# A change to a kernel

A Trainium2 kernel in raw Bass. Each change is traced through the code before it is run; then its result is given, and at the end why.

## The inputs

From the reference program:

~~~python
kernel_name = 'mk_seq_postln_d2_jaxref_r8_927d2f'
~~~

The reference program's inputs, by name, type and shape:

~~~text
L0_attn_x: float32 [4, 512, 256]
L0_attn_wq: float32 [256, 2048]
L0_attn_w_down: float32 [256, 128]
L0_attn_w_up: float32 [128, 4096]
L0_attn_wo: float32 [2048, 256]
L0_ffn_W_router: float32 [256, 8]
L0_ffn_W_gate: float32 [256, 688]
L0_ffn_W_up: float32 [256, 688]
L0_ffn_W_down: float32 [688, 256]
L0_ffn_sA_gate: float32 [256, 8]
L0_ffn_sB_gate: float32 [8, 688]
L0_ffn_sA_up: float32 [256, 8]
L0_ffn_sB_up: float32 [8, 688]
L0_ffn_sA_down: float32 [688, 8]
L0_ffn_sB_down: float32 [8, 256]
L0_ffn_A_gate: float32 [8, 256, 8]
L0_ffn_B_gate: float32 [8, 8, 688]
L0_ffn_A_up: float32 [8, 256, 8]
L0_ffn_B_up: float32 [8, 8, 688]
L0_ffn_A_down: float32 [8, 688, 8]
L0_ffn_B_down: float32 [8, 8, 256]
L0_ffn_expert_bias: float32 [8]
L1_attn_Wq: float32 [256, 2048]
L1_attn_Wk: float32 [256, 2048]
L1_attn_Wv: float32 [256, 2048]
L1_attn_Wo: float32 [2048, 256]
L1_attn_bo: float32 [256]
L1_ffn_gate_w: float32 [64, 256]
L1_ffn_w_gate: float32 [64, 256, 176]
L1_ffn_w_up: float32 [64, 256, 176]
L1_ffn_w_down: float32 [64, 176, 256]
L1_ffn_sw_gate: float32 [256, 352]
L1_ffn_sw_up: float32 [256, 352]
L1_ffn_sw_down: float32 [352, 256]
~~~

## The kernel

This version passes the check below. Parts that the changes do not touch are left out, as marked.

~~~python
from contextlib import ExitStack
import numpy as np
import concourse.bass as bass
from concourse import mybir
ALU = mybir.AluOpType
ACT = mybir.ActivationFunctionType
AX_X = mybir.AxisListType.X
F32 = mybir.dt.float32
F32R = mybir.dt.float32r
BF16 = mybir.dt.bfloat16
U32 = mybir.dt.uint32
P = 128
BATCH, T, D = 4, 512, 256
# ... lines 14 to 16 left out
KD = D // P
HEADS, DH = 16, 128
PAIRS = HEADS // 2
STEPS = 2 * BATCH
EPS = 1e-5
F0, E0, R0 = 688, 8, 8
# ... lines 23 to 30 stand in the diff
ROW = D + E1
F1S = 352
F1T = [(0, 118), (118, 117), (235, 117)]
# ... lines 34 to 42 left out
HALVES = ((0, 0), (0, 1), (1, 0))
def program(nc, io, out):
    ctx = ExitStack()
    with ctx:
# ... lines 47 to 51 left out
        ps = ctx.enter_context(nc.psum_tensor("ps", [P, 8, 512], F32))
        BS, BA, BW, BO = 0, 2, 4, 7
        def place(name, kb, shape, dt=F32):
            with ExitStack() as stack:
                if kb:
                    stack.enter_context(nc.sbuf_tensor(name + "_below", [P, int(kb * 256)], F32))
                return stack.enter_context(nc.sbuf_tensor(name, shape, dt))
# ... lines 59 to 89 left out
        probs = [place(f"probs{i}", 154 + 5 * i, [P, 10 * P]) for i in range(2)]
        pT = place("pT", 164, [P, TPB - 1, T], F32R)
        pT_low = place("pT_low", 191, [P, TPB - 1, T], F32R)
# ... lines 93 to 108 stand in the diff
        hidT = place("hidT", 76, [M0, FT0, T])
        hid_low = place("hid_low", 76, [M0, FT0, T], F32R)
        hid_high = [place(f"hid_high{j}", at, [M0, 2, T], F32R) for j, at in enumerate((170, 186, 154))]
        haT = place("haT", 88, [NL, T])
        xa = place("xa", 90, [P, TPB, 2 * NL])
        ha = place("ha", 92.5, [P, TPB, NL])
# ... lines 115 to 131 left out
        CH = 4 * P
# ... lines 133 to 220 left out
        w0_hi, w0_lo, w0_first = wd_hi, wd_lo, 1
        dn_hi, dn_lo, dn_first = wd_hi, wd_lo, 7
# ... lines 223 to 270 left out
        qt_ready, qnhi_ready, qnlo_ready, kvohi_ready, kvolo_ready = (
            sem("qt_ready"), sem("qnhi_ready"), sem("qnlo_ready"), sem("kvohi_ready"), sem("kvolo_ready"))
# ... lines 273 to 281 stand in the diff
        logits_ready, sig_ready, xa_ready, xa_turned = sem("logits_ready"), sem("sig_ready"), sem("xa_ready"), sem("xa_turned")
        xahi_ready, xalo_ready = sem("xahi_ready"), sem("xalo_ready")
        gate_ready, gated_ready, hid_ready = sem("gate_ready"), sem("gated_ready"), sem("hid_ready")
# ... lines 285 to 294 left out
        x_dram = io["L0_attn_x"].rearrange("b (i p) d -> b p i d", p=P)
        out_dram = out.rearrange("b (i p) d -> b p i d", p=P)
        wq_dram = io["L0_attn_wq"].rearrange("(k p) n -> p k n", p=P)
        wup_dram = io["L0_attn_w_up"].rearrange("p (h w d) -> p h w d", w=2, d=DH)
        wo_dram = io["L0_attn_wo"].rearrange("(h p) n -> p h n", p=DH)
# ... lines 300 to 309 left out
        down_dram = io["L1_ffn_w_down"].rearrange("x (p k) n -> p x (k n)", k=2)
        def wait_rows(engine, b):
            engine.wait_ge(rows_stored[b], rows_stored_first[b] + (48 if b == 0 else 32))
# ... lines 313 to 319 stand in the diff
            return 4 if b else BA
        def logits_bank(b):
# ... lines 322 to 329 left out
        def _(sp):
# ... lines 331 to 339 left out
            sp.dma_start(rope[:], io["rope"].rearrange("w p t -> p w t")).then_inc(rope_loaded, 16)
            sp.dma_start(wv[:], wup_dram[:, :, 1, :]).then_inc(wvo_loaded, 16)
            sp.dma_start(wo[:], wo_dram).then_inc(wvo_loaded, 16)
# ... lines 343 to 354 stand in the diff
                    sp.dma_start(la_in[:, :, at:at + R0], io["L0_ffn_sA_" + name].rearrange("(k p) n -> p k n", p=P)).then_inc(la_loaded, 16)
# ... lines 356 to 362 stand in the diff
                sp.dma_start(dn[0:size, lo:hi, D:D + R0],
                             io["L0_ffn_sA_down"][inner, :].rearrange("(i p) n -> p i n", p=size)).then_inc(dn_loaded, 16)
                for i in range(lo, hi):
                    sp.dma_start(dn[0:size, i, D + R0:D + NL].rearrange("p (e r) -> p e r", r=R0),
                                 io["L0_ffn_A_down"][:, F0S[i][0]:F0S[i][0] + size, :].rearrange("e p r -> p e r")).then_inc(dn_loaded, 16)
            sp.dma_start(ebias[:], io["L0_ffn_expert_bias"].rearrange("(a e) -> a e", a=1).broadcast_to([P, E0])).then_inc(la_loaded, 16)
            w3 = {n: io["L1_attn_W" + n].rearrange("(k p) n -> p k n", p=P) for n in "qkv"}
            wo3_dram = io["L1_attn_Wo"].rearrange("(j p) n -> p j n", p=P)
            sp.wait_ge(roped, 4 * STEPS * PAIRS)
            load_small()
            sp.dma_start(bo_sb[:], io["L1_attn_bo"].rearrange("(a e) -> a e", a=1).broadcast_to([P, D])).then_inc(dn_loaded, 16)
            sp.wait_ge(acc_added, 4 * STEPS * PAIRS)
            sp.dma_start(ldn[0:R0, :], io["L0_ffn_sB_down"]).then_inc(dn_loaded, 16)
            sp.dma_start(ldn[R0:NL, :], io["L0_ffn_B_down"].rearrange("e r n -> (e r) n")).then_inc(dn_loaded, 16)
            def load_chunk(c):
                cols = bass.ds(c * CH, CH)
                wait_past(sp, wq3_ready, PPC * c)
                sp.dma_start(wq3_in[:], w3["q"][:, :, cols]).then_inc(wq3_loaded, 16)
                wait_past(sp, wv3_ready, c)
                sp.dma_start(wv3_in[:], w3["v"][:, :, cols]).then_inc(wv3_loaded, 16)
                sp.dma_start(wv_end[:], io["L1_attn_Wv"][D - 1:D, cols].broadcast_to([P, CH])).then_inc(wv3_loaded, 16)
# ... lines 384 to 386 left out
                sp.dma_start(wk3_in[:], w3["k"][:, :, cols]).then_inc(wk3_loaded, 16)
# ... lines 388 to 405 left out
            for w, name in enumerate(("gate", "up")):
                sp.dma_start(sw_in[:, :, w, :], io["L1_ffn_sw_" + name].rearrange("(k p) n -> p k n", p=P)).then_inc(sw_loaded, 16)
            sp.dma_start(gw_in[:], io["L1_ffn_gate_w"]).then_inc(sw_loaded, 16)
            sp.dma_start(swd[:, 0, :], io["L1_ffn_sw_down"][0:118, :]).then_inc(sw_loaded, 16)
            sp.dma_start(swd[0:117, 1:3, :], io["L1_ffn_sw_down"][118:352, :].rearrange("(i p) n -> p i n", p=117)).then_inc(sw_loaded, 16)
            load_key_sums(BLOCKS - 1, (BATCH - 1) % 2)
            def load_hidden(s):
                i = s % RING
                for w, name in enumerate(("gate", "up")):
                    sp.dma_start(eg[i][:, :, w, :, :].rearrange("p x k n -> p x (k n)"),
                                 io["L1_ffn_w_" + name].rearrange("x (p k) n -> p x (k n)", k=2)[:, 4 * s:4 * s + 4, :]).then_inc(e_loaded[i], 16)
            def load_down(s):
                i = s % RING
                for lo, hi in ((0, 80), (80, IH)):
                    sp.dma_start(ed[i][lo:hi].rearrange("p x k n -> p x (k n)"),
                                 down_dram[lo:hi, 4 * s:4 * s + 4, :]).then_inc(e_loaded[i], 16)
# ... lines 422 to 449 left out
            for lo in (0, TPB // 2):
                hi = lo + TPB // 2
                sp.wait_ge(last_done, last_done_first + hi)
                sp.dma_start(out_dram[BATCH - 1][:, lo:hi, :], fin[:, (BATCH - 1) * TPB + lo:(BATCH - 1) * TPB + hi, :]).then_inc(stored, 16)
            sp.wait_ge(stored, 16 * (BATCH + 1))
        @block.gpsimd
        def _(pool):
# ... lines 457 to 481 left out
            def weights_rest(o, whole, hi, turned, ready, count, signal):
                pool.wait_ge(roped, 4 * turned)
                pool.wait_ge(ready, count)
                nc.gpsimd.tensor_tensor(o, whole, hi.bitcast(F32), ALU.subtract).then_inc(signal, 1)
# ... lines 486 to 514 left out
            def x2_rest(b):
                pool.wait_ge(x2hi_ready, b + 1)
                t = slice(b * TPB, b * TPB + TPB)
                nc.gpsimd.memset(x2[0][:, t, D - 1:D].bitcast(F32), 1.0).then_inc(x2_ones, 1)
                nc.gpsimd.memset(x2[1][:, t, D - 1:D].bitcast(F32), 0.0).then_inc(x2_ones, 1)
# ... lines 520 to 526 stand in the diff
                if m == 1:
# ... lines 528 to 539 stand in the diff
            root(3)
            x2_rest(0)
            pool.wait_ge(acc_added, 4 * STEPS * PAIRS)
            pool3_done = [0, 0]
            def halve(whole, hi, lo, ready, between=None):
# ... lines 545 to 547 left out
                nc.gpsimd.tensor_tensor(hi, whole, one.broadcast_to(list(whole.shape)), ALU.mult).then_inc(pool3, 1)
# ... lines 549 to 552 left out
                nc.gpsimd.tensor_tensor(lo, whole, hi.bitcast(F32), ALU.subtract).then_inc(ready, 1)
            def halve_wq3(p):
                j = slice(p * P, (p + 1) * P)
# ... lines 556 to 595 left out
            def root16(b, n):
                at = slice(b * TPB, b * TPB + TPB)
                pool.wait_ge(var_ready, n)
                nc.gpsimd.tensor_tensor(rstd16[:, at], vareps16[:, at], halfp[:], ALU.pow).then_inc(rstd_ready, 1)
            def chunk3(c, first, last):
                for b in range(BATCH):
                    n = c * BATCH + b
                    for i in range(TPB):
# ... lines 604 to 609 left out
                        nc.gpsimd.tensor_tensor(qk[:], q3[:], ksb[b % 2][:], ALU.mult).then_inc(qk_ready, 1)
# ... lines 611 to 670 left out
        def _(act):
            def copy(o, i):
                return nc.scalar.activation(o, i, ACT.Copy)
# ... lines 674 to 679 left out
            def x_halves(b):
                for k in range(KD):
                    act.wait_ge(x_turned, 2 * b + k + 1)
                    copy(xT[0][:, k, b * T:(b + 1) * T], ps[:, 2 * b + k, :]).then_inc(xhi_ready, 1)
            def c_halves(b):
                act.wait_ge(c_ready, b + 1)
                copy(cT[0][:, b * T:(b + 1) * T], ps[:, b, :]).then_inc(chi_ready, 1)
            def u_high(j):
                act.wait_ge(u_copied, 8 + j)
                copy(U_high[:, 2 * j:2 * j + 2, :], U[:, 2 * j:2 * j + 2, :]).then_inc(uhi_ready, 1)
            nc.scalar.dma_start(wd_in[:], io["L0_attn_w_down"].rearrange("(k p) n -> p k n", p=P)).then_inc(wd_loaded, 16)
            act.wait_ge(consts_ready, 5)
            copy(identr[:], ident[:]).then_inc(consts_ready, 1)
            x_halves(0)
            act.wait_ge(wd_loaded, 16)
            copy(wd[0][:], wd_in[:]).then_inc(wd_hi, 1)
# ... lines 696 to 703 left out
            for b in range(BATCH):
                act.wait_ge(c_turned, b + 1)
                copy(c_tok[0][:, b, :, :], ps[:, 4 + b, 0:(TPB - 1) * P].rearrange("p (i l) -> p i l", i=TPB - 1))
                copy(c_end[:, b, :], ps[:, 4 + b, (TPB - 1) * P:T]).then_inc(ctok_ready, 1)
            for j in range(4):
                act.wait_ge(wv_turned, j + 1)
                copy(wvT[:, 4 * j:4 * j + 4, :], ps[:, (0, 1, 4, 5)[j], :].rearrange("p (i l) -> p i l", i=4)).then_inc(wvT_ready, 1)
            for j in range(8):
                act.wait_ge(u_ready, j + 1)
                copy(U[:, 2 * j:2 * j + 2, :], ps[:, (6, 7, 0, 1, 4, 5, 6, 7)[j], :].rearrange("p (i l) -> p i l", i=2)).then_inc(u_copied, 1)
            u_high(0)
            def x1_halves(b):
                for k in range(KD):
                    act.wait_ge(x1_turned, b * KD + (k + 1))
                    copy(x1T[b % 2][0][:, k, :], ps[:, x1_bank(b) + k, :]).then_inc(x1hi_ready, 1)
            def step(g, n, first, last):
# ... lines 720 to 732 left out
                if not start:
                    act.wait_ge(pv_done, s)
                    copy(oT_high[:], ps[:, BO, :]).then_inc(ot_copied, 1)
# ... lines 736 to 747 left out
                copy(pT[:, 1, P:2 * P], ps[:, BW + 2, 2 * P:3 * P]).then_inc(pt_copied, 1)
                act.wait_ge(transposed, 3 * s + 2)
                copy(pT[:, :, 2 * P:3 * P], ps[:, BW, 0:3 * P].rearrange("p (k q) -> p k q", q=P)).then_inc(pt_copied, 1)
                act.wait_ge(transposed, 3 * s + 3)
                copy(pT[:, :, 3 * P:4 * P], ps[:, BW + 1, 0:3 * P].rearrange("p (k q) -> p k q", q=P)).then_inc(pt_copied, 1)
                copy(pT_end[:], ps[:, BW + 1, 3 * P:4 * P]).then_inc(pt_copied, 1)
# ... lines 754 to 769 left out
            def scores0(b):
                act.wait_ge(logits_ready, b + 1)
                if b == 0:
                    act.wait_ge(w0_lo, w0_first + 3)
                bank = logits_bank(b)
                nc.scalar.activation(sig[:].rearrange("p (k i) e -> p k i e", k=2),
                                     ps[:, bank:bank + 2, 0:2 * NA].rearrange("p k (i c) -> p k i c", i=2)[:, :, :, 0:E0],
                                     ACT.Sigmoid).then_inc(sig_ready, 1)
            def xa_halves(b):
                for w in range(2):
                    act.wait_ge(xa_turned, b * 2 + (w + 1))
                    copy(xaT[0][:, w, :], ps[0:NL, xa_bank(b) + w, :]).then_inc(xahi_ready, 1)
            def x2_halves(b, bank):
                for k in range(KD):
                    act.wait_ge(x2_turned, b * KD + (k + 1))
                    copy(x2T[b][0][:, k, :], ps[:, bank + k, :]).then_inc(x2Thi_ready, 1)
            def x2_rows(b):
                act.wait_ge(x2_ready, b * TPB + TPB)
# ... lines 788 to 807 stand in the diff
                        dn_halves(m - 1)
                    if m == 4 and not last:
# ... lines 810 to 818 left out
                copy(haT[:], ps[0:NL, 6, :]).then_inc(haT_ready, 1)
# ... lines 820 to 825 left out
            copy(oT_high[:], ps[:, BO, :]).then_inc(ot_copied, 1)
# ... lines 827 to 831 left out
            def keys(n, p, bank=1):
# ... lines 833 to 835 left out
                relu(k3[0][:, p, :], ps[:, bank, :]).then_inc(khi_ready, 1)
            def grams(n, half):
                for k in (1, 0):
# ... lines 839 to 842 left out
                    copy(g3[:, k, :], ps[:, 2 + k, :]).then_inc(g_copied, 1)
# ... lines 844 to 846 left out
            def turned(u):
# ... lines 848 to 850 left out
                copy(qn3[0][:], ps[:, 4, :].rearrange("p (j t) -> p j t", j=PPC)).then_inc(qnhi_ready, 1)
            def x3_halves(b):
                for k in range(KD):
                    act.wait_ge(x3_turned, b * KD + (k + 1))
                    copy(x3T[b][0][:, k, :], ps[:, x3_bank(b, k), :]).then_inc(x3hi_ready, 1)
            def chunk3(c, first, last):
                for b in range(BATCH):
                    n = c * BATCH + b
                    for i in range(TPB):
# ... lines 860 to 869 left out
                        if i == 0:
# ... lines 871 to 873 left out
                            for h in range(2):
                                r = slice(64 * h, 64 * h + 64)
                                copy(kvT[0][r, :, r], ps[r, 2, :].rearrange("p (j e) -> p j e", j=PPC)[:, :, r]).then_inc(kvhi_ready, 1)
# ... lines 877 to 887 left out
                        if b == 3 and i == 2 and not last:
                            act.wait_ge(wo3_loaded, 16 * c + 32)
                            act.wait_ge(kvo_ready, 2 * n + 2)
                            copy(wo3[0][:], wo3_in[:]).then_inc(wo3_hi, 1)
                        if b == 3 and i == 3 and not last:
                            act.wait_ge(wq3_loaded, 16 * c + 32)
                            for k in range(KD):
                                copy(wq3[0][:, k, :], wq3_in[:, k, :]).then_inc(wq3_hi, 1)
                        if i == 2 and last and b == 3:
                            x3_halves(1)
                        if i == 3 and last and b == 2:
                            act.wait_ge(sw_loaded, 5 * 16)
                            act.wait_ge(gw_turned, 1)
                            copy(gwT[0][:], ps[:, 5, 0:KD * E1].rearrange("p (k e) -> p k e", k=KD)).then_inc(sw_hi, 1)
                            act.wait_ge(q_ready, (BLOCKS - 1) * TPB)
                            copy(sw[0][:], sw_in[:]).then_inc(sw_hi, 1)
# ... lines 904 to 930 left out
            def gate4(b, m):
                f, size = F1T[m]
# ... lines 933 to 965 left out
            def gate(s):
# ... lines 967 to 1007 left out
        def _(dve):
            def rest(o, whole, hi):
                return nc.vector.tensor_tensor(o, whole, hi.bitcast(F32), ALU.subtract)
# ... lines 1011 to 1083 left out
            def step(g, n, first, last):
# ... lines 1085 to 1106 left out
                if last:
# ... lines 1108 to 1110 left out
                    if n == 5:
                        dve.wait_ge(rstd_ready, 1)
                        nc.vector.scalar_tensor_tensor(out=shift1[:], in0=meanvar[:, :, 0], scalar=-1.0, in1=rstd[:],
                                                       op0=ALU.mult, op1=ALU.mult).then_inc(shift_ready, 1)
                    if n == 6:
                        x1_rests(0)
            def x1_rests(b):
                for k in range(KD):
                    dve.wait_ge(x1hi_ready, b * KD + (k + 1))
                    rest(x1T[b % 2][1][:, k, :], ps[:, x1_bank(b) + k, :], x1T[b % 2][0][:, k, :]).then_inc(x1lo_ready, 1)
            def add(s, n):
                b, hh = n // 2, n % 2
                dve.wait_ge(rinv_ready, s + 1)
                for j, i in enumerate(OUT_TILES):
# ... lines 1125 to 1128 left out
                    nc.vector.scalar_tensor_tensor(out=a, in0=ps[:, out_bank(i), (i % 2) * D:(i % 2 + 1) * D],
                                                   scalar=rinv[:, hh, i:i + 1], in1=a,
                                                   op0=ALU.mult, op1=ALU.add).then_inc(acc_added, 1)
# ... lines 1132 to 1140 left out
            def norm1(b, part):
                if part == 0:
                    statistics(tiles(b), None)
                if part == 1:
                    dve.wait_ge(rstd_ready, 2 * b)
                    dve.wait_ge(x1_turned, 2 * b)
                    for i, a in enumerate(tiles(b)):
                        nc.vector.tensor_scalar(x1s[:, i, :], a, meanvar[:, i, 0:1], rstd[:, i:i + 1],
                                                ALU.subtract, ALU.mult).then_inc(x1_ready, 1)
# ... lines 1150 to 1152 left out
            def route0(b):
                bank = logits_bank(b)
# ... lines 1155 to 1180 left out
                link(nc.vector.tensor_tensor(wnext[:, :, 1:1 + E0], picked[:],
                                             den[:].rearrange("p (i a) -> p i a", a=1).broadcast_to([P, TPB, E0]), ALU.mult))
                settle()
                for i in range(TPB):
                    w = wnext[:, i:i + 1, :].rearrange("p a (e r) -> p a e r", r=1).broadcast_to([P, 2, 1 + E0, R0])
                    nc.vector.tensor_tensor(
                        xa[:, i, :].rearrange("p (w e r) -> p w e r", w=2, r=R0),
                        ps[:, bank + i // 2, (i % 2) * NA + E0:(i % 2 + 1) * NA].rearrange("p (w e r) -> p w e r", w=2, r=R0),
                        w, ALU.mult).then_inc(xa_ready, 1)
            def take_weights():
                link(nc.vector.tensor_scalar(wexp[:], wnext[:], 1.0, None, ALU.mult))
            def xa_rests(b):
                for w in range(2):
                    dve.wait_ge(xahi_ready, b * 2 + (w + 1))
                    rest(xaT[1][:, w, :], ps[0:NL, xa_bank(b) + w, :], xaT[0][:, w, :]).then_inc(xalo_ready, 1)
            def x2_rests(b, bank):
                for k in range(KD):
                    dve.wait_ge(x2Thi_ready, b * KD + (k + 1))
                    rest(x2T[b][1][:, k, :], ps[:, bank + k, :], x2T[b][0][:, k, :]).then_inc(x2Tlo_ready, 1)
            def norm2(b):
                for i, a in enumerate(tiles(b)):
                    nc.vector.tensor_scalar(a, a, meanvar[:, i, 0:1], rstd[:, i:i + 1],
                                            ALU.subtract, ALU.mult).then_inc(x2_ready, 1)
# ... lines 1204 to 1206 left out
                return nc.vector.tensor_tensor(r, r, bo_sb[:].rearrange("p (a n) -> p a n", a=1).broadcast_to([P, TPB, D]), ALU.add)
            def hid_rest(b, m):
                size = F0S[m][1]
# ... lines 1210 to 1228 stand in the diff
                        dn_rest(m - 2)
                    if m < 3 and not last:
                        norm1(b + 1, m)
                    if m == 4 and not last:
                        x1_rests(b + 1)
# ... lines 1234 to 1240 stand in the diff
                    route0(b + 1)
                else:
                    x2_rests(1, 4)
                    link(add_bias(1))
                for i in range(TPB):
# ... lines 1246 to 1249 left out
                    nc.vector.tensor_tensor(ha[:, i, :].rearrange("p (e r) -> p e r", r=R0),
                                            ps[:, i, D:D + NL].rearrange("p (e r) -> p e r", r=R0),
                                            wexp[:, i, :].rearrange("p (e r) -> p e r", r=1).broadcast_to([P, 1 + E0, R0]),
                                            ALU.mult).then_inc(ha_ready, 1)
# ... lines 1254 to 1257 left out
                for i, a in enumerate(tiles(b)):
# ... lines 1259 to 1265 left out
            link(nc.vector.memset(wnext[:], 1.0 / R0))
            dve.wait_ge(w0_lo, w0_first + 4)
# ... lines 1268 to 1278 left out
            def keys(n, p, bank=1):
                dve.wait_ge(khi_ready, 4 * n + (p + 1))
                relu_rest(k3[1][:, p, :], ps[:, bank, :], k3[0][:, p, :]).then_inc(klo_ready, 1)
            def turned(u):
                dve.wait_ge(qnhi_ready, u + 1)
                rest(qn3[1][:], ps[:, 4, :].rearrange("p (j t) -> p j t", j=PPC), qn3[0][:]).then_inc(qnlo_ready, 1)
# ... lines 1285 to 1288 left out
            def statistics16(b, source, between=None):
# ... lines 1290 to 1297 left out
                at = slice(b * TPB, b * TPB + TPB)
                nc.vector.tensor_scalar(vareps16[:, at], meanvar16[:, at, 1], EPS, None, ALU.add).then_inc(var_ready, 1)
            def rows4(b):
                dve.wait_ge(rstd_ready, b + 9)
                for i in range(TPB):
                    t = b * TPB + i
                    nc.vector.tensor_scalar(rows[b][:, i, 0:D], acc[:, t, :], meanvar16[:, t, 0:1], rstd16[:, t:t + 1],
                                            ALU.subtract, ALU.mult).then_inc(x3_ready, 1)
            def x3_rests(b):
                for k in range(KD):
                    dve.wait_ge(x3hi_ready, b * KD + (k + 1))
                    rest(x3T[b][1][:, k, :], ps[:, x3_bank(b, k), :], x3T[b][0][:, k, :]).then_inc(x3lo_ready, 1)
# ... lines 1310 to 1313 left out
            def chunk3(c, first, last):
                for b in range(BATCH):
                    n = c * BATCH + b
                    for i in range(TPB):
# ... lines 1318 to 1336 left out
                        if i == 1:
                            for k in range(2):
                                dve.wait_ge(kvohi_ready, 2 * n + (k + 1))
                                at = slice(2 * k, 2 * k + 2)
                                rest(kvo[1][:, at, :], ps[:, 3 + 2 * k, :].rearrange("p (j n) -> p j n", j=2),
                                     kvo[0][:, at, :]).then_inc(kvolo_ready, 1)
# ... lines 1343 to 1391 left out
            def hidden4(b, m):
                f, size = F1T[m]
# ... lines 1394 to 1465 left out
            def match_slots(q):
                dve.wait_ge(idx_turned, q + 1)
                at = slice(4 * q, 4 * q + 4)
# ... lines 1469 to 1473 left out
            def find_repeats(h):
                at = slice(2 * h, 2 * h + 2)
# ... lines 1476 to 1565 left out
            def last_shift(b):
                dve.wait_ge(rstd_ready, 13 + b)
                at = slice(b * TPB, b * TPB + TPB)
# ... lines 1569 to 1584 left out
        def _(pe):
            def mm3(o, lhs, rhs, start, stop):
                for j, (a, c) in enumerate(HALVES):
                    last = pe.matmul(o, lhs(a), rhs(c), start=start and j == 0, stop=stop and j == 2)
                return last
# ... lines 1590 to 1699 left out
            def step(g, n, first, last_pair):
# ... lines 1701 to 1703 left out
                def scores(i):
                    if not (first and n == 0 and i < 2):
                        pe.wait_ge(probs_ready, 4 * s + i - 1)
                    bank = BS + i % 2
# ... lines 1708 to 1725 left out
                for i in range(TPB):
# ... lines 1727 to 1734 left out
                    bank = BW + (2, 2, 0, 1)[i]
                    for k in range(i + 1):
                        at = k if i != 1 else k + 1
# ... lines 1738 to 1748 left out
            def first_products(b):
# ... lines 1750 to 1752 left out
                for i in range(TPB):
                    for k in range(KD):
                        last = mm3(ps[:, logits_bank(b) + i // 2, (i % 2) * NA:(i % 2 + 1) * NA],
                                   lambda a: x1T[b % 2][a][:, k, i * P:(i + 1) * P], lambda c: la[c][:, k, :], k == 0, k == KD - 1)
                last.then_inc(logits_ready, 1)
            def turn_xa(b, which=(0, 1)):
                pe.wait_ge(xa_ready, b * TPB + TPB)
                pe.wait_ge(x1lo_ready, b * KD + KD)
                for w in which:
                    for i in range(TPB):
                        last = pe.transpose(ps[0:NL, xa_bank(b) + w, i * P:(i + 1) * P], xa[:, i, w * NL:(w + 1) * NL], ident[:])
                    last.then_inc(xa_turned, 1)
            def turn_x2(b, bank):
                pe.wait_ge(x2_ready, b * TPB + TPB)
                for k in range(KD):
                    for i in range(TPB):
                        last = pe.transpose(ps[:, bank + k, i * P:(i + 1) * P],
                                            acc[:, b * TPB + i, k * P:(k + 1) * P], ident[:])
# ... lines 1771 to 1786 stand in the diff
                    for w in range(2):
                        if not first:
                            pe.wait_ge(ffn_added, (b - 1) * TPB + 2 * w + m + 1)
                        if not (first and w):
                            base(m, w)
                if first:
                    project_out(STEPS * PAIRS - 1, PAIRS - 1, STEPS - 1)
                pe.wait_ge(xalo_ready, b * 2 + 2)
# ... lines 1795 to 1801 stand in the diff
                    if m == 4 and not last_one:
                        turn_x1(b + 1)
                    if m == 3 and last_one:
                        turn_x2(0, 4)
                if not last_one:
                    first_products(b + 1)
                else:
# ... lines 1809 to 1815 stand in the diff
                    if last_one and i == 2:
                        pe.wait_ge(x2Tlo_ready, 2 * KD)
                        turn_x2(2, 4)
                    t = slice(i * P, (i + 1) * P)
                    for m, (f, size) in enumerate(F0S):
                        rows_in = hid_high[m // 2][0:size, m % 2, t]
                        pe.matmul(ps[:, i, 0:D + NL], rows_in, dn_high[m // 3][0:size, m % 3, :], start=m == 0, stop=False)
                        pe.matmul(ps[:, i, 0:D + NL], rows_in, dn_low[0:size, m, :], start=False, stop=False)
                    if i == 0:
                        pe.wait_ge(hidlo_ready, hidlo_first + b * FT0 + FT0)
                    for m, (f, size) in enumerate(F0S):
                        last = pe.matmul(ps[:, i, 0:D + NL], hid_low[0:size, m, t], dn_high[m // 3][0:size, m % 3, :],
                                         start=False, stop=m == FT0 - 1)
                    last.then_inc(down_ready, 1)
                for i in range(TPB):
# ... lines 1831 to 1833 left out
                    last = pe.transpose(ps[0:NL, 6, i * P:(i + 1) * P], ha[:, i, :], ident[:])
# ... lines 1835 to 1838 left out
                for i in range(TPB):
                    pe.matmul(ps[:, i, 0:D], haT[:, i * P:(i + 1) * P], ldn[:], start=False, stop=True,
                              skip_group_check=True).then_inc(ffn_ready, 1)
            pe.wait_ge(w0_lo, w0_first + 3)
            first_products(0)
            pv_and(STEPS * PAIRS - 1, STEPS - 1)
            pe.wait_ge(w0_lo, w0_first + 3)
# ... lines 1846 to 1848 left out
            pe.wait_ge(w0_lo, w0_first + 6)
# ... lines 1850 to 1996 left out
            def gate_up4(b, m):
                f, size = F1T[m]
# ... lines 1999 to 2012 left out
            def turn_slots():
                pe.wait_ge(kept_ready, 1)
                pe.wait_ge(consts4, 3)
                for x in range(4):
                    last = pe.matmul(ps[32 * x:32 * x + 32, 3, 2 * P:2 * P + GROUPS], kept[:], lanes[:, x, :], start=True, stop=True,
                                     skip_group_check=True)
# ... lines 2019 to 2182 left out
def kernel(**inputs):
# ... lines 2184 to 2186 left out
    arrays, io = {}, {}
    for name in _INS + ["rope"]:
        a = rope_tables() if name == "rope" else np.ascontiguousarray(inputs[name])
        arrays[f"in_{name}_dram"] = a
        io[name] = nc.dram_tensor(f"in_{name}_dram", a.shape, mybir.dt.from_np(a.dtype), kind="ExternalInput").ap()
# ... lines 2192 to 2194 left out
~~~

## The check

Each version is built for the chip and then run in the instruction-level simulator with its race detector on. The run must end, and the outputs must be finite and agree with the reference within bounds. A version can fail by a data race, a semaphore race, a deadlock, NaN or inf, wrong values, a read of memory that it has not written, or a refusal by the build. The simulator fills memory that was never written with NaN and refuses most reads of bytes that still belong to an earlier tile.

## Change 1, to the kernel above

~~~diff
--- before.py
+++ after.py
@@ -23,8 +23,9 @@
 NL = (1 + E0) * R0
 NA = E0 + 2 * NL
 FT0 = 6
-F0S = [(i * 115, 115) for i in range(4)] + [(460, 114), (574, 114)]
-M0 = 115
+F0S = [(i * 128, 128) for i in range(4)] + [(512, 112), (624, 64)]
+M0 = 128
+LB = 2 * F0 + F0S[-1][1]
 E1, I1, CAP, TOP1 = 64, 176, 32, 6
 IH = I1 // 2
 GROUPS = E1 * CAP // P
@@ -93,16 +94,16 @@
         pT_end = place("pT_end", 207, [P, P])
         oT_high = place("oT_high", 172, [P, T], F32R)
         oT_low = place("oT_low", 197, [P, T], F32R)
-        gu_in = place("gu_in", 89, [P, KD, 2, F0])
-        lb_in = place("lb_in", 137, [NL, 2, F0])
+        gu_in = place("gu_in", 89, [P, KD, 2 * F0])
+        lb_in = place("lb_in", 137, [NL, LB])
         dn = place("dn", 174, [M0, FT0, D + NL])
         la_in = place("la_in", 143, [P, KD, NA])
         dn_low = place("dn_low", 191, [M0, FT0, D + NL], F32R)
         dn_high = [place(f"dn_high{j}", at, [M0, FT0 // 2, D + NL], F32R) for j, at in enumerate((198.6875, 150))]
         ldn = place("ldn", 140, [NL, D])
-        gu = [place(f"gu{h}", 20 + 11 * h, [P, KD, 2, F0], F32R) for h in range(2)]
-        lb = [place(f"lb{h}", 42 + 5.5 * h, [NL, 2, F0], F32R) for h in range(2)]
-        la = [place(f"la{h}", 53 + 1.25 * h, [P, KD, NA], F32R) for h in range(2)]
+        gu = [place(f"gu{h}", 20 + 11 * h, [P, KD, 2 * F0], F32R) for h in range(2)]
+        lb = [place(f"lb{h}", 42 + 5.625 * h, [NL, LB], F32R) for h in range(2)]
+        la = [place(f"la{h}", 53.25 + 1.25 * h, [P, KD, NA], F32R) for h in range(2)]
         x1T = [[place(f"x1T{i}{h}", at + 4 * h, [P, KD, T], F32R) for h in range(2)] for i, at in enumerate((60, 102))]
         xaT = [place(f"xaT{h}", 56 + 12 * h, [NL, 2, T], F32R) for h in range(2)]
         gated = [place(f"gated{h}", 72 + 2 * h, [M0, T]) for h in range(2)]
@@ -273,9 +274,9 @@
         out3_ready, added3 = sem("out3_ready"), sem("added3")
         gu_loaded, lb_loaded, la_loaded, dn_loaded = sem("gu_loaded"), sem("lb_loaded"), sem("la_loaded"), sem("dn_loaded")
         e_loaded = x_in + [gu_loaded, lb_loaded]
-        e_loaded_first = (16, 16, 16, 16, 32, 64)
+        e_loaded_first = (16, 16, 16, 16, 48, 96)
         rows_stored = [sem("rows_stored"), rope_loaded, la_loaded, dn_loaded]
-        rows_stored_first = (0, 16, 16 * 8, 16 * 13)
+        rows_stored_first = (0, 16, 16 * 8, 16 * 15)
         dchain = sem("dchain")
         var_ready, rstd_ready = sem("var_ready"), sem("rstd_ready")
         x1_ready, x1_turned, x1hi_ready, x1lo_ready = sem("x1_ready"), sem("x1_turned"), sem("x1hi_ready"), sem("x1lo_ready")
@@ -313,7 +314,7 @@
         def wait_gathered(engine, quarters):
             for q in quarters:
                 engine.wait_ge(gathered[q], 16 * (GROUPS // 4))
-        w0_pieces = [([h[:, k, w, :] for h in gu], gu_in[:, k, w, :]) for w in (1, 0) for k in range(KD)]
+        w0_pieces = [([h[:, k, F0 * w:F0 * w + F0] for h in gu], gu_in[:, k, F0 * w:F0 * w + F0]) for w in (1, 0) for k in range(KD)]
         w0_pieces.insert(2, ([h[:] for h in la], la_in[:]))
         w0_pieces.append(([h[:] for h in lb], lb_in[:]))
         def x1_bank(b):
@@ -343,12 +344,18 @@
             with sp.Fori(1, PAIRS) as g:
                 load_pair(g)
             sp.wait_ge(out_ready, 2 * STEPS * (PAIRS - 2))
-            for w, name in enumerate(("gate", "up")):
-                sp.dma_start(gu_in[:, :, w, :], io["L0_ffn_W_" + name].rearrange("(k p) n -> p k n", p=P)).then_inc(gu_loaded, 16)
+            f, size = F0S[-1]
+            gate_dram, up_dram = (io["L0_ffn_W_" + name].rearrange("(k p) n -> p k n", p=P) for name in ("gate", "up"))
+            sp.dma_start(gu_in[:, :, 0:F0], gate_dram).then_inc(gu_loaded, 16)
+            sp.dma_start(gu_in[:, :, F0:F0 + size], up_dram[:, :, f:F0]).then_inc(gu_loaded, 16)
+            sp.dma_start(gu_in[:, :, F0 + size:2 * F0], up_dram[:, :, 0:f]).then_inc(gu_loaded, 16)
             def load_small():
                 for w, name in enumerate(("gate", "up")):
-                    sp.dma_start(lb_in[0:R0, w, :], io["L0_ffn_sB_" + name]).then_inc(lb_loaded, 16)
-                    sp.dma_start(lb_in[R0:NL, w, :], io["L0_ffn_B_" + name].rearrange("e r n -> (e r) n")).then_inc(lb_loaded, 16)
+                    for to, lo, hi in ((0, 0, F0),) if w == 0 else ((F0 + size, f, F0), (F0 + 2 * size, 0, f)):
+                        cols = slice(to, to + hi - lo)
+                        sp.dma_start(lb_in[0:R0, cols], io["L0_ffn_sB_" + name][:, lo:hi]).then_inc(lb_loaded, 16)
+                        sp.dma_start(lb_in[R0:NL, cols],
+                                     io["L0_ffn_B_" + name][:, :, lo:hi].rearrange("e r n -> (e r) n")).then_inc(lb_loaded, 16)
                 sp.dma_start(la_in[:, :, 0:E0], io["L0_ffn_W_router"].rearrange("(k p) n -> p k n", p=P)).then_inc(la_loaded, 16)
                 for w, name in enumerate(("gate", "up")):
                     at = E0 + w * NL
@@ -356,7 +363,7 @@
                     for k in range(KD):
                         sp.dma_start(la_in[:, k, at + R0:at + NL].rearrange("p (e r) -> p e r", r=R0),
                                      io["L0_ffn_A_" + name].rearrange("e (k p) r -> k p e r", p=P)[k]).then_inc(la_loaded, 16)
-            for lo, hi, size in ((0, 4, 115), (4, 6, 114)):
+            for lo, hi, size in ((0, 4, 128), (4, 5, 112), (5, 6, 64)):
                 inner = slice(F0S[lo][0], F0S[hi - 1][0] + size)
                 sp.dma_start(dn[0:size, lo:hi, 0:D],
                              io["L0_ffn_W_down"][inner, :].rearrange("(i p) n -> p i n", p=size)).then_inc(dn_loaded, 16)
@@ -520,7 +527,8 @@
                 nc.gpsimd.tensor_tensor(x2[1][:, t, 0:D - 1], acc[:, t, 0:D - 1], x2[0][:, t, 0:D - 1].bitcast(F32),
                                         ALU.subtract).then_inc(x2lo_ready, 1)
             pool.wait_ge(roped, 4 * PROJECTIONS)
-            pool.wait_ge(gu_loaded, 32)
+            pool.wait_ge(gu_loaded, 48)
+            nc.gpsimd.memset(lb_in[:, F0:F0 + F0S[-1][1]], 0.0).then_inc(w0_hi, 1)
             for m, (halves, whole) in enumerate(w0_pieces):
                 if m == 2:
                     pool.wait_ge(la_loaded, 8 * 16)
@@ -528,12 +536,12 @@
                     root(1)
                     pool.wait_ge(rstd_ready, 1)
                 if m == 5:
-                    pool.wait_ge(lb_loaded, 64)
+                    pool.wait_ge(lb_loaded, 96)
                 one = ones[0:whole.shape[0], :]
                 if len(whole.shape) == 3:
                     one = one.rearrange("p (a n) -> p a n", a=1)
                 nc.gpsimd.tensor_tensor(halves[0], whole, one.broadcast_to(list(whole.shape)), ALU.mult).then_inc(w0_hi, 1)
-                pool.wait_ge(w0_hi, w0_first + m + 1)
+                pool.wait_ge(w0_hi, w0_first + 1 + m + 1)
                 nc.gpsimd.tensor_tensor(halves[1], whole, halves[0].bitcast(F32), ALU.subtract).then_inc(w0_lo, 1)
             pool.wait_ge(w0_lo, w0_first + 6)
             root(2)
@@ -788,20 +796,22 @@
                 t = bass.ds(b * TPB, TPB)
                 copy(x2[0][:, t, 0:D - 1], acc[:, t, 0:D - 1]).then_inc(x2hi_ready, 1)
             def dn_halves(j):
-                act.wait_ge(dn_loaded, 13 * 16)
+                act.wait_ge(dn_loaded, 15 * 16)
                 if j:
                     act.wait_ge(acc_added, 4 * STEPS * PAIRS)
                 if j == 0:
                     copy(dn_high[0][:], dn[:, 0:3, :]).then_inc(dn_hi, 1)
                 else:
                     copy(dn_high[1][:, 0:1, :], dn[:, 3:4, :])
-                    copy(dn_high[1][0:114, 1:3, :], dn[0:114, 4:6, :]).then_inc(dn_hi, 1)
+                    copy(dn_high[1][0:112, 1:2, :], dn[0:112, 4:5, :])
+                    copy(dn_high[1][0:64, 2:3, :], dn[0:64, 5:6, :]).then_inc(dn_hi, 1)
             def ffn0(b, last):
                 for m, (f, size) in enumerate(F0S):
                     act.wait_ge(gate_ready, b * FT0 + (m + 1))
                     if m >= 2:
                         act.wait_ge(hid_ready, b * FT0 + (m - 1))
-                    nc.scalar.activation(gated[m % 2][0:size, :], ps[0:size, m % 2, :], ACT.Silu).then_inc(gated_ready, 1)
+                    o = gated[m % 2][0:size, :] if m < FT0 - 1 else gated[m % 2][64:64 + size, :]
+                    nc.scalar.activation(o, ps[0:size, m % 2, :], ACT.Silu).then_inc(gated_ready, 1)
                     act.wait_ge(hid_ready, b * FT0 + (m + 1))
                     copy(hid_high[m // 2][0:size, m % 2, :], hidT[0:size, m, :]).then_inc(hidhi_ready, 1)
                     if b == 0 and m in (1, 2):
@@ -1210,19 +1220,24 @@
                 dve.wait_ge(hidhi_ready, hidhi_first + b * FT0 + (m + 1))
                 rest(hid_low[0:size, m, :], hidT[0:size, m, :], hid_high[m // 2][0:size, m % 2, :]).then_inc(hidlo_ready, 1)
             def dn_rest(j):
-                dve.wait_ge(dn_hi, dn_first + j + 1)
+                dve.wait_ge(dn_hi, dn_first + 1 + j + 1)
                 if j == 0:
                     rest(dn_low[:, 0:3, :], dn[:, 0:3, :], dn_high[0][:]).then_inc(dn_lo, 1)
                 else:
                     rest(dn_low[:, 3:4, :], dn[:, 3:4, :], dn_high[1][:, 0:1, :])
-                    rest(dn_low[0:114, 4:6, :], dn[0:114, 4:6, :], dn_high[1][0:114, 1:3, :]).then_inc(dn_lo, 1)
+                    rest(dn_low[0:112, 4:5, :], dn[0:112, 4:5, :], dn_high[1][0:112, 1:2, :])
+                    rest(dn_low[0:64, 5:6, :], dn[0:64, 5:6, :], dn_high[1][0:64, 2:3, :]).then_inc(dn_lo, 1)
             def ffn0(b, last):
                 for m, (f, size) in enumerate(F0S):
                     dve.wait_ge(gated_ready, b * FT0 + (m + 1))
                     if m == 0 and not (isinstance(b, int) and b == 0):
                         wait_past(dve, down_ready, b * TPB)
-                    nc.vector.tensor_tensor(hidT[0:size, m, :], gated[m % 2][0:size, :], ps[0:size, 2 + m % 2, :],
-                                            ALU.mult).then_inc(hid_ready, 1)
+                    if m < FT0 - 1:
+                        nc.vector.tensor_tensor(hidT[0:size, m, :], gated[m % 2][0:size, :], ps[0:size, 2 + m % 2, :],
+                                                ALU.mult).then_inc(hid_ready, 1)
+                    else:
+                        nc.vector.tensor_tensor(hidT[0:size, m, :], gated[m % 2][64:64 + size, :], ps[64:64 + size, m % 2, :],
+                                                ALU.mult).then_inc(hid_ready, 1)
                     if m:
                         hid_rest(b, m - 1)
                     if b == 0 and m in (2, 3):
@@ -1234,7 +1249,7 @@
                     if m == 3 and last:
                         x2_rests(0, 4)
                     if m == 4 and last:
-                        dve.wait_ge(dn_loaded, 13 * 16)
+                        dve.wait_ge(dn_loaded, 15 * 16)
                         link(add_bias(0))
                 hid_rest(b, FT0 - 1)
                 if not last:
@@ -1771,16 +1786,24 @@
                     last.then_inc(x2_turned, 1)
             def base_products(b, m, w):
                 f, size = F0S[m]
+                if m == FT0 - 1:
+                    for k in range(KD):
+                        mm3(ps[:, m % 2, :], lambda a: gu[a][:, k, f:f + 2 * size], lambda c: x1T[b % 2][c][:, k, :], k == 0, False)
+                    return
+                at = f + w * (F0 + F0S[-1][1])
                 for k in range(KD):
-                    mm3(ps[0:size, 2 * w + m % 2, :], lambda a: gu[a][:, k, w, f:f + size],
+                    mm3(ps[0:size, 2 * w + m % 2, :], lambda a: gu[a][:, k, at:at + size],
                         lambda c: x1T[b % 2][c][:, k, :], k == 0, False)
             def ffn0(b, first, last_one):
                 def base(m, w):
                     base_products(b, m, w)
                 def lora(m, w):
                     f, size = F0S[m]
-                    last = mm3(ps[0:size, 2 * w + m % 2, :], lambda a: lb[a][:, w, f:f + size],
-                               lambda c: xaT[c][:, w, :], False, True)
+                    at, wide, bank = f + w * (F0 + 2 * F0S[-1][1]), size, 2 * w + m % 2
+                    if m == FT0 - 1:
+                        at, wide, bank = f + w * size, 2 * size, m % 2
+                    last = mm3(ps[0:wide, bank, :], lambda a: lb[a][:, at:at + wide],
+                               lambda c: xaT[c][:, w, :], False, w == 1 or m < FT0 - 1)
                     if w:
                         last.then_inc(gate_ready, 1)
                 for m in range(2):
@@ -1795,7 +1818,7 @@
                 for m in range(FT0):
                     if m >= 2:
                         pe.wait_ge(hid_ready, b * FT0 + (m - 1))
-                        for w in range(2):
+                        for w in range(2 if m < FT0 - 1 else 1):
                             base(m, w)
                     for w in range(2):
                         lora(m, w)
@@ -1809,7 +1832,7 @@
                     pe.wait_ge(x2Tlo_ready, KD)
                     turn_x2(1, 4)
                 if first:
-                    pe.wait_ge(dn_loaded, 13 * 16)
+                    pe.wait_ge(dn_loaded, 15 * 16)
                     pe.wait_ge(dn_lo, dn_first + 2)
                 pe.wait_ge(hidhi_ready, hidhi_first + b * FT0 + FT0)
                 for i in range(TPB):
~~~

### Trace

1. Hunks in order.
 - Constants: F0S becomes 4×128, 112, 64; M0=128; LB=1440.
 - Tiles: gu_in/gu flatten to [P,KD,1376]; lb_in/lb become [NL,1440]; lb1 moves to 47.625 and la to 53.25.
 - Semaphore bases: gu 48, lb 96, dn 15.
 - w0_pieces: new slices.
 - sp loads: gu in 3 DMAs, lb in 6, dn groups (0,4,128), (4,5,112), (5,6,64).
 - pool: a memset of lb_in that increments w0_hi; waits shifted by 1.
 - act: dn_halves in three copies on j=1; the last Silu writes partitions 64:128.
 - dve: dn_rest wait +1 and three rests; the last product reads partitions 64:128.
 - pe: tile 5 merges gate and up in bank 1; new column offsets; dn waits of 15*16.

2. Sizes. `F0S`: 0, 128, 256, 384, then 512+112=624, then 624+64=688=F0. No column is lost. NL=72, NA=152.

3. SBUF placement.
 - lb is 1440*4=5760 B=5.625 KiB: lb0 42 to 47.625, lb1 47.625 to 53.25.
 - la is 2*152*4=1216 B=1.1875 KiB: 53.25 to 54.4375 and 54.5 to 55.6875. xaT0 starts at 56.
 - gu is 10.75 KiB per half, ending at 41.75. No new overlap among these.
 - lb_in runs 137 to 142.625; la_in starts at 143.
 - The extra quarter KiB at la1's end could touch an earlier tile whose declaration is left out; that cannot be settled here.

4. Does ldn (140 to 141) destroy lb_in before the pool reads it? It covers lb_in columns 768 to 1023, read by piece 5. sp issues ldn after `sp.wait_ge(acc_added, 4 * STEPS * PAIRS)`. The last additions need `project_out(STEPS * PAIRS - 1, ...)`, which PE issues in ffn0 after `pe.wait_ge(w0_lo, w0_first + 6)`. So piece 5's second half has completed first. Closed.

5. gu columns. DMA layout: gate 0:688, up[624:688] at 688:752, up[0:624] at 752:1376.
 - m=0, w=1: `at = f + w * (F0 + 64)` = 752, up column 0.
 - m=4, w=1: 512+752=1264, ending at 1376.
 - m=5: 624:752 is 64 gate columns then 64 up columns.
 All correct. Pieces 0:688 and 688:1376 cover every column for both k.

6. lb columns. Gate 0:688, zeros 688:752, up tail 752:816, up[0:624] at 816:1440.
 - m=5, w=0: 624:752, gate tail plus zeros.
 - m=5, w=1: at=688, 688:816, zeros plus up tail.
 - m=0, w=1: 0+688+128=816. m=4: 1328:1440.
 With xaT gate, the up rows receive zero; with xaT up, the gate rows receive zero. Correct.

7. Python scope. load_small uses `f` and `size` from the sp function, and `for lo, hi, size in (... (5, 6, 64))` rebinds `size` before load_small() is called. Does the late binding spoil the columns? The last trip leaves size=64, equal to F0S[-1][1]; `f` stays 624 in the printed lines; `lo` and `hi` are local to load_small. Columns come out 752 and 816 as needed. Closed, by coincidence of values.

8. DMA counts. gu: 3*16=48, matching `pool.wait_ge(gu_loaded, 48)`. lb: (1+2)*2*16=96. dn: three groups of 2, plus 6 A loads, plus bo, plus two ldn =15. All three dn waits and rows_stored_first use 15. e_loaded_first has 48 and 96. Row slices: 0:512 as 4×128, 512:624, 624:688. For `[:, :, lo:hi]` the e step is R0 times the r step, so "(e r)" is still one step.

9. w0_hi counts. It is wd_hi: ACT's copy gives 1, the memset 2, piece 0 gives 3. The wait is w0_first+1+0+1=3. Piece 5 gives 8 and its wait is 1+1+5+1=8. dn_halves(0) gives 9; dn_rest(0) waits 7+1+0+1=9; j=1 gives and waits 10. w0_lo has no extra increment, so dn_lo's base of 7 stands. Can dn_halves' increment meet a pool wait early? dn_halves runs in ffn0(0), past PE's w0_lo+6, hence past all the pool waits. Closed.

10. The memset. It writes lb_in[:, 688:752], bytes 2752 to 3008, which no DMA column range touches. The Skill's GPSIMD page warns that consecutive Pool instructions do not order the cores; here piece 0's wait of 3 needs the memset's increment before piece 5 reads. Earlier owner of those bytes: the loads there wait roped 4*STEPS*PAIRS, the memset waits 4*PROJECTIONS. PROJECTIONS' definition is left out; if it is the same count the order is the same. That remains an unsettled point.

11. Tile 5 in PSUM. base(5) runs once, on ps[:, 1, :], after hid_ready b*6+4, so tile 3's Silu of bank 1 and product are finished. Tile 4 uses banks 0 and 2 meanwhile. start is set on k=0, j=0 over 128 partitions; lora w=0 has stop False, w=1 stop True and increments gate_ready. The stationary operand has 128 columns and one bank takes 512 fp32. Legal.

12. Silu for m=5 reads ps[0:64,1] and writes gated[1][64:128]; DVE then reads gated[1][64:128] and ps[64:128,1] and writes hidT[0:64,5]. Is the partition shift legal? The Skill's Vector page models the start quadrants of inputs and output separately, so differing starts are expressed; both inputs start at 64, one in SBUF and one in PSUM, within the one-PSUM-input limit. Its two-SBUF-input hang does not apply. ACT and DVE on bank 1 are ordered by gated_ready. Gate row r sits at 64+r, beside up row r. Correct.

13. Reuse. gated[1] at m=5 waits hid_ready of m=3; the next batch's m=1 follows ACT's own wait for hid_ready b*6+6. Down products in banks 0 to 3 wait for all hidhi_ready, so DVE's read of bank 1 is over. The next batch's bases still wait ffn_added.

14. Down weights. dn tiles 0 to 3 fill 128 partitions, tile 4 fills 112, tile 5 fills 64. dn_halves and dn_rest use exactly those partitions, and the matmuls use 0:size with m//3 and m%3. No unwritten row is read.

15. Weighing: every printed count, column and bank agrees. The riskiest access is DVE's product over the merged bank, closed by gated_ready following gate_ready. Residual risk is a race on the early memset at 137 KiB or on the shifted la, depending on left-out lines. The forecast is that the version passes.

Verdict before the run: it passes the check (chance of passing: 80 in 100).

### Result

The version passed the check.

## Why change 1 passed

A near version was refused by the build:

~~~text
AssertionError: matmul: the stationary operand (lhsT) lowers to [[2752, 128], [688, 2], [1, 64]], which must be a [K, M] pattern with exactly one free dimension (got 3 dims including the partition dim); slice or rearrange lhsT so its free dims merge (the compiler back end: "RHS AP can only have one free dimension")
  line 1815, in ffn0: base(m, w)
  line 1790, in base: base_products(b, m, w)
  line 1783, in base_products: mm3(ps[:, m % 2, :], lambda a: gu[a][:, k, :, f:f + size], lambda c: x1T[b % 2][c][:, k, :], k == 0, False)
  line 1595, in mm3: last = pe.matmul(o, lhs(a), rhs(c), start=start and j == 0, stop=stop and j == 2)
~~~

From that version to this one (the hunks that bear on the fault; 7 others are left out):

~~~diff
--- before.py
+++ after.py
@@ -94,6 +95,6 @@
         oT_high = place("oT_high", 172, [P, T], F32R)
         oT_low = place("oT_low", 197, [P, T], F32R)
-        gu_in = place("gu_in", 89, [P, KD, 2, F0])
-        lb_in = place("lb_in", 137, [NL, 2, F0])
+        gu_in = place("gu_in", 89, [P, KD, 2 * F0])
+        lb_in = place("lb_in", 137, [NL, LB])
         dn = place("dn", 174, [M0, FT0, D + NL])
         la_in = place("la_in", 143, [P, KD, NA])
@@ -101,7 +102,7 @@
         dn_high = [place(f"dn_high{j}", at, [M0, FT0 // 2, D + NL], F32R) for j, at in enumerate((198.6875, 150))]
         ldn = place("ldn", 140, [NL, D])
-        gu = [place(f"gu{h}", 20 + 11 * h, [P, KD, 2, F0], F32R) for h in range(2)]
-        lb = [place(f"lb{h}", 42 + 5.5 * h, [NL, 2, F0], F32R) for h in range(2)]
-        la = [place(f"la{h}", 53 + 1.25 * h, [P, KD, NA], F32R) for h in range(2)]
+        gu = [place(f"gu{h}", 20 + 11 * h, [P, KD, 2 * F0], F32R) for h in range(2)]
+        lb = [place(f"lb{h}", 42 + 5.625 * h, [NL, LB], F32R) for h in range(2)]
+        la = [place(f"la{h}", 53.25 + 1.25 * h, [P, KD, NA], F32R) for h in range(2)]
         x1T = [[place(f"x1T{i}{h}", at + 4 * h, [P, KD, T], F32R) for h in range(2)] for i, at in enumerate((60, 102))]
         xaT = [place(f"xaT{h}", 56 + 12 * h, [NL, 2, T], F32R) for h in range(2)]
@@ -344,10 +345,16 @@
                 load_pair(g)
             sp.wait_ge(out_ready, 2 * STEPS * (PAIRS - 2))
-            for w, name in enumerate(("gate", "up")):
-                sp.dma_start(gu_in[:, :, w, :], io["L0_ffn_W_" + name].rearrange("(k p) n -> p k n", p=P)).then_inc(gu_loaded, 16)
+            f, size = F0S[-1]
+            gate_dram, up_dram = (io["L0_ffn_W_" + name].rearrange("(k p) n -> p k n", p=P) for name in ("gate", "up"))
+            sp.dma_start(gu_in[:, :, 0:F0], gate_dram).then_inc(gu_loaded, 16)
+            sp.dma_start(gu_in[:, :, F0:F0 + size], up_dram[:, :, f:F0]).then_inc(gu_loaded, 16)
+            sp.dma_start(gu_in[:, :, F0 + size:2 * F0], up_dram[:, :, 0:f]).then_inc(gu_loaded, 16)
             def load_small():
                 for w, name in enumerate(("gate", "up")):
-                    sp.dma_start(lb_in[0:R0, w, :], io["L0_ffn_sB_" + name]).then_inc(lb_loaded, 16)
-                    sp.dma_start(lb_in[R0:NL, w, :], io["L0_ffn_B_" + name].rearrange("e r n -> (e r) n")).then_inc(lb_loaded, 16)
+                    for to, lo, hi in ((0, 0, F0),) if w == 0 else ((F0 + size, f, F0), (F0 + 2 * size, 0, f)):
+                        cols = slice(to, to + hi - lo)
+                        sp.dma_start(lb_in[0:R0, cols], io["L0_ffn_sB_" + name][:, lo:hi]).then_inc(lb_loaded, 16)
+                        sp.dma_start(lb_in[R0:NL, cols],
+                                     io["L0_ffn_B_" + name][:, :, lo:hi].rearrange("e r n -> (e r) n")).then_inc(lb_loaded, 16)
                 sp.dma_start(la_in[:, :, 0:E0], io["L0_ffn_W_router"].rearrange("(k p) n -> p k n", p=P)).then_inc(la_loaded, 16)
                 for w, name in enumerate(("gate", "up")):
@@ -1781,8 +1789,9 @@
                 if m == FT0 - 1:
                     for k in range(KD):
-                        mm3(ps[:, m % 2, :], lambda a: gu[a][:, k, :, f:f + size], lambda c: x1T[b % 2][c][:, k, :], k == 0, False)
+                        mm3(ps[:, m % 2, :], lambda a: gu[a][:, k, f:f + 2 * size], lambda c: x1T[b % 2][c][:, k, :], k == 0, False)
                     return
+                at = f + w * (F0 + F0S[-1][1])
                 for k in range(KD):
-                    mm3(ps[0:size, 2 * w + m % 2, :], lambda a: gu[a][:, k, w, f:f + size],
+                    mm3(ps[0:size, 2 * w + m % 2, :], lambda a: gu[a][:, k, at:at + size],
                         lambda c: x1T[b % 2][c][:, k, :], k == 0, False)
             def ffn0(b, first, last_one):
~~~

The most fragile place is tile 5, where gate and up become one 128-column stationary operand. The rule comes from the message: lhsT must have exactly one free dimension.

In the near version `gu[a][:, k, :, f:f + size]` lowered to `[[2752, 128], [688, 2], [1, 64]]`. These are two 64-column runs 688 elements apart, which cannot merge, so the build refused it in `base_products`.

Here `gu` is `[P, KD, 2 * F0]`, and `sp.dma_start(gu_in[:, :, F0:F0 + size], up_dram[:, :, f:F0])` puts the up tail at columns 688:752, directly after gate columns 624:688. `gu[a][:, k, f:f + 2 * size]` is therefore 624:752, one run of 128 at step 1.

The move shifts the other up columns by 64, and `at = f + w * (F0 + F0S[-1][1])` follows them: tile 0 starts at 752, and tile 4 runs from 1264 to 1376. Together with `sp.dma_start(gu_in[:, :, F0 + size:2 * F0], up_dram[:, :, 0:f])`, every column is loaded once and read in the matching order.

On a chip. No chip run of this version is shown, and a pass in the simulator leaves that open.

The trace in hindsight. The forecast was right. Step 5 decided it, with its 624:752 "64 gate columns then 64 up columns". Step 11 then called the operand legal from its 128 columns, without naming the one-free-dimension rule that refused the near version.



Step 12 rested the shifted Silu write on a Vector page, which does not speak for ScalarE; the run settles it for the checker only. Step 4 relied on `ffn0` being called after the printed wait, a call left out. The doubts in step 3 about the tile past `la`, and in step 10 about `PROJECTIONS`, are settled for the checker by the pass.

To carry over. When two weight slices are merged into one stationary operand, write out its lowered pattern and check that the columns form a single free dimension. If the storage is reordered to achieve that, recompute every other slice's offset against the new load ranges.
